# Staging the per-head G evacuation through compact tiles spread by DMA, and splitting the LayerNorm scale chain on GpSimd

A Trainium2 kernel in raw Bass, reviewed for correctness before it was run.

## The reference

~~~python
import numpy as np
import jax
import jax.numpy as jnp
def _softmax(x, axis=-1):
    return jax.nn.softmax(x, axis=axis)
def _gelu(x):
    return jax.nn.gelu(x, approximate=True)
def _silu(x):
    return jax.nn.silu(x)
def _sigmoid(x):
    return jax.nn.sigmoid(x)
def _layernorm(x, axis=-1, eps=1e-05):
    m = jnp.mean(x, axis=axis, keepdims=True)
    v = jnp.var(x, axis=axis, keepdims=True)
    return (x - m) / jnp.sqrt(v + eps)
def _scatter_add(tgt, idx, src, axis=0):
    return tgt.at[idx].add(src)
def _segment_sum(src, seg, n):
    return jax.ops.segment_sum(src, seg, n)
kernel_name = 'mk_audio_tower_d1_tok_audfeat256_r4_a49ae5'
def setup_inputs(seed: int=0):
    np.random.seed(seed)
    _w = jnp.asarray
    def _rec_inputs():
        import jax
        import jax.numpy as jnp
        _rk = jax.random.key(seed)
        x = jax.random.uniform(jax.random.fold_in(_rk, 1), (32, 4, 250), jnp.float32, 0.0, 0.999986)
        return x
    x = _rec_inputs()
    def _L0_tok_setup():
        import jax, jax.numpy as jnp
        import numpy as np
        T = 8
        key = jax.random.key(seed)
        ks = jax.random.split(key, 9)
        bs, dims, L, d = (16, 4, 512, 64)
        x = jax.random.uniform(ks[0], (bs, dims, L), dtype=jnp.float32)
        s_in = 1.0 / np.sqrt(dims)
        s_d = 1.0 / np.sqrt(d)
        W1 = jax.random.uniform(ks[1], (d, dims), minval=-s_in, maxval=s_in, dtype=jnp.float32)
        b1 = jax.random.uniform(ks[2], (d,), minval=-s_in, maxval=s_in, dtype=jnp.float32)
        W2 = jax.random.uniform(ks[3], (d, d), minval=-s_d, maxval=s_d, dtype=jnp.float32)
        b2 = jax.random.uniform(ks[4], (d,), minval=-s_d, maxval=s_d, dtype=jnp.float32)
        W3 = jax.random.uniform(ks[5], (d, dims), minval=-s_in, maxval=s_in, dtype=jnp.float32)
        b3 = jax.random.uniform(ks[6], (d,), minval=-s_in, maxval=s_in, dtype=jnp.float32)
        W4 = jax.random.uniform(ks[7], (d, d), minval=-s_d, maxval=s_d, dtype=jnp.float32)
        b4 = jax.random.uniform(ks[8], (d,), minval=-s_d, maxval=s_d, dtype=jnp.float32)
        return dict(x=x, W1=W1, b1=b1, W2=W2, b2=b2, W3=W3, b3=b3, W4=W4, b4=b4)
    _L0_tok_all = _L0_tok_setup()
    _L0_tok_in = {k: v for k, v in _L0_tok_all.items() if k in ('W1', 'b1', 'W2', 'b2', 'W3', 'b3', 'W4', 'b4')}
    del _L0_tok_all
    def _L0_attn_setup():
        import jax, jax.numpy as jnp
        import numpy as np
        EPS = 1e-05
        def _ln(x, scale):
            mu = jnp.mean(x, axis=-1, keepdims=True)
            var = jnp.var(x, axis=-1, keepdims=True)
            return (x - mu) / jnp.sqrt(var + EPS) * scale
        key = jax.random.key(seed)
        k = jax.random.split(key, 8)
        B, S, E, H = (4, 512, 64, 8)
        n_layer = 12
        x = jax.random.normal(k[0], (B, S, E), dtype=jnp.float32)
        e = jax.random.normal(k[1], (B, S, E), dtype=jnp.float32)
        p = jax.random.normal(k[2], (S, E), dtype=jnp.float32)
        W_q = 0.02 * jax.random.normal(k[3], (H, E, E), dtype=jnp.float32)
        W_k = 0.02 * jax.random.normal(k[4], (H, E, E), dtype=jnp.float32)
        W_v = 0.02 * jax.random.normal(k[5], (H, E, E), dtype=jnp.float32)
        W_o = 0.02 / np.sqrt(2 * n_layer) * jax.random.normal(k[6], (E, H * E), dtype=jnp.float32)
        gamma = jnp.ones((1, H, 1, 1), dtype=jnp.float32)
        ln_scale = jnp.ones((E,), dtype=jnp.float32)
        return {'x': x, 'e': e, 'p': p, 'ln_scale': ln_scale, 'W_q': W_q, 'W_k': W_k, 'W_v': W_v, 'W_o': W_o, 'gamma': gamma}
    _L0_attn_all = _L0_attn_setup()
    _L0_attn_in = {k: v for k, v in _L0_attn_all.items() if k in ('e', 'p', 'ln_scale', 'W_q', 'W_k', 'W_v', 'W_o', 'gamma')}
    del _L0_attn_all
    def _L0_ffn_setup():
        import jax, jax.numpy as jnp
        import numpy as np
        B, S, H, F, E, K = (8, 1024, 64, 128, 16, 2)
        EPS = 1e-05
        key = jax.random.key(seed)
        ks = jax.random.split(key, 9)
        sc = 0.02
        return {'x': jax.random.normal(ks[0], (B, S, H), dtype=jnp.float32), 'gate_w': jax.random.normal(ks[1], (H, E), dtype=jnp.float32) * sc, 'gate_b': jnp.zeros((E,), dtype=jnp.float32), 'w1': jax.random.normal(ks[2], (E, H, F), dtype=jnp.float32) * sc, 'b1': jnp.zeros((E, F), dtype=jnp.float32), 'w2': jax.random.normal(ks[3], (E, F, H), dtype=jnp.float32) * sc, 'b2': jnp.zeros((E, H), dtype=jnp.float32), 'gamma': jnp.ones((H,), dtype=jnp.float32), 'beta': jnp.zeros((H,), dtype=jnp.float32)}
    _L0_ffn_all = _L0_ffn_setup()
    _L0_ffn_in = {k: v for k, v in _L0_ffn_all.items() if k in ('gate_w', 'gate_b', 'w1', 'b1', 'w2', 'b2', 'gamma', 'beta')}
    del _L0_ffn_all
    return {'x': x, 'L0_tok_W1': _L0_tok_in['W1'], 'L0_tok_b1': _L0_tok_in['b1'], 'L0_tok_W2': _L0_tok_in['W2'], 'L0_tok_b2': _L0_tok_in['b2'], 'L0_tok_W3': _L0_tok_in['W3'], 'L0_tok_b3': _L0_tok_in['b3'], 'L0_tok_W4': _L0_tok_in['W4'], 'L0_tok_b4': _L0_tok_in['b4'], 'L0_attn_e': _L0_attn_in['e'], 'L0_attn_p': _L0_attn_in['p'], 'L0_attn_ln_scale': _L0_attn_in['ln_scale'], 'L0_attn_W_q': _L0_attn_in['W_q'], 'L0_attn_W_k': _L0_attn_in['W_k'], 'L0_attn_W_v': _L0_attn_in['W_v'], 'L0_attn_W_o': _L0_attn_in['W_o'], 'L0_attn_gamma': _L0_attn_in['gamma'], 'L0_ffn_gate_w': _L0_ffn_in['gate_w'], 'L0_ffn_gate_b': _L0_ffn_in['gate_b'], 'L0_ffn_w1': _L0_ffn_in['w1'], 'L0_ffn_b1': _L0_ffn_in['b1'], 'L0_ffn_w2': _L0_ffn_in['w2'], 'L0_ffn_b2': _L0_ffn_in['b2'], 'L0_ffn_gamma': _L0_ffn_in['gamma'], 'L0_ffn_beta': _L0_ffn_in['beta']}
def reference(x, L0_tok_W1, L0_tok_b1, L0_tok_W2, L0_tok_b2, L0_tok_W3, L0_tok_b3, L0_tok_W4, L0_tok_b4, L0_attn_e, L0_attn_p, L0_attn_ln_scale, L0_attn_W_q, L0_attn_W_k, L0_attn_W_v, L0_attn_W_o, L0_attn_gamma, L0_ffn_gate_w, L0_ffn_gate_b, L0_ffn_w1, L0_ffn_b1, L0_ffn_w2, L0_ffn_b2, L0_ffn_gamma, L0_ffn_beta):
    import jax
    import jax.numpy as jnp
    def _L0_tok_ref(x, W1, b1, W2, b2, W3, b3, W4, b4):
        import jax, jax.numpy as jnp
        import numpy as np
        T = 8
        a = jnp.einsum('bdl,od->blo', x, W1) + b1
        bs, L, d = a.shape
        zcol = jnp.zeros((bs, 1, d), a.dtype)
        shift_r = lambda v: jnp.concatenate([zcol, v[:, :-1]], axis=1)
        shift_l = lambda v: jnp.concatenate([v[:, 1:], zcol], axis=1)
        up = jnp.zeros_like(a)
        down = jnp.zeros_like(a)
        for _ in range(T):
            up = jax.nn.relu(a + shift_r(up) @ W2.T + b2)
            down = jax.nn.relu(a + shift_l(down) @ W2.T + b2)
        c = jnp.einsum('bdl,od->blo', x, W3) + b3
        miu = jax.nn.relu(c + (shift_r(up) @ W4.T + b4) + (shift_l(down) @ W4.T + b4))
        return miu
    def _L0_attn_ref(x, e, p, ln_scale, W_q, W_k, W_v, W_o, gamma):
        import jax, jax.numpy as jnp
        import numpy as np
        EPS = 1e-05
        def _ln(x, scale):
            mu = jnp.mean(x, axis=-1, keepdims=True)
            var = jnp.var(x, axis=-1, keepdims=True)
            return (x - mu) / jnp.sqrt(var + EPS) * scale
        B, S, E = x.shape
        H = W_q.shape[0]
        xn = _ln(x, ln_scale)
        Q = jnp.einsum('bse,hef->bhsf', xn, W_q)
        K = jnp.einsum('bse,hef->bhsf', xn, W_k)
        V = jnp.einsum('bse,hef->bhsf', xn, W_v)
        q2 = jnp.sum(Q * Q, axis=-1)[..., :, None]
        k2 = jnp.sum(K * K, axis=-1)[..., None, :]
        qk = jnp.einsum('bhsf,bhtf->bhst', Q, K)
        sqdist = jnp.maximum(q2 + k2 - 2.0 * qk, 0.0)
        scores = jnp.exp(-gamma * sqdist)
        out = jnp.einsum('bhst,bhtf->bhsf', scores, V)
        out = out.transpose(0, 2, 1, 3).reshape(B, S, H * E)
        return out @ W_o.T
    def _L0_ffn_ref(x, gate_w, gate_b, w1, b1, w2, b2, gamma, beta):
        import jax, jax.numpy as jnp
        import numpy as np
        B, S, H, F, E, K = (8, 1024, 64, 128, 16, 2)
        EPS = 1e-05
        gate_logits = x @ gate_w + gate_b
        topk_vals, topk_idx = jax.lax.top_k(gate_logits, K)
        topk_w = jax.nn.softmax(topk_vals, axis=-1)
        h = jax.nn.relu(jnp.einsum('bsh,ehf->bsef', x, w1) + b1)
        expert_out = jnp.einsum('bsef,efh->bseh', h, w2) + b2
        sel = jnp.take_along_axis(expert_out, topk_idx[:, :, :, None], axis=2)
        moe = jnp.sum(topk_w[..., None] * sel, axis=2)
        y = x + moe
        mu = jnp.mean(y, axis=-1, keepdims=True)
        var = jnp.var(y, axis=-1, keepdims=True)
        return (y - mu) / jnp.sqrt(var + EPS) * gamma + beta
    h = _L0_tok_ref(x, L0_tok_W1, L0_tok_b1, L0_tok_W2, L0_tok_b2, L0_tok_W3, L0_tok_b3, L0_tok_W4, L0_tok_b4)
    h = h + _L0_attn_ref(_layernorm(h, axis=-1), L0_attn_e, L0_attn_p, L0_attn_ln_scale, L0_attn_W_q, L0_attn_W_k, L0_attn_W_v, L0_attn_W_o, L0_attn_gamma)
    h = h + _L0_ffn_ref(_layernorm(h, axis=-1), L0_ffn_gate_w, L0_ffn_gate_b, L0_ffn_w1, L0_ffn_b1, L0_ffn_w2, L0_ffn_b2, L0_ffn_gamma, L0_ffn_beta)
    return h
_drawn_inputs = setup_inputs
def setup_inputs(seed=0):
    import zlib
    import numpy as np
    out = dict(_drawn_inputs(seed))
    spreads = {'L0_attn_ln_scale': (1.0, 0.2),
     'L0_attn_gamma': (1.0, 0.2),
     'L0_ffn_gate_b': (0.0, 0.1),
     'L0_ffn_b1': (0.0, 0.8),
     'L0_ffn_b2': (0.0, 0.1),
     'L0_ffn_gamma': (1.0, 0.2),
     'L0_ffn_beta': (0.0, 0.1)}
    factors = {'L0_ffn_w1': 5.306, 'L0_ffn_w2': 3.525}
    for name, (base, spread) in spreads.items():
        noise = np.random.default_rng([zlib.crc32(name.encode()), seed]).standard_normal(out[name].shape)
        drawn = base * np.exp(spread * noise) if base else spread * noise
        out[name] = jnp.asarray(drawn.astype(out[name].dtype))
    for name, factor in factors.items():
        out[name] = (out[name] * factor).astype(out[name].dtype)
    return out
~~~

## The kernel before

This version passed the check below.

Parts that the change does not touch are left out, as marked.

~~~python
from contextlib import ExitStack
import numpy as np
import concourse.bass as bass
from concourse import mybir
ALU = mybir.AluOpType
ACT = mybir.ActivationFunctionType
AX = mybir.AxisListType
F32 = mybir.dt.float32
F32R = mybir.dt.float32r
BF16 = mybir.dt.bfloat16
ds = bass.ds
B, D_IN, L = 32, 4, 250
D = 64
H = 8
E = 16
F = 128
G = 16
R = 128 // E
STEPS = 8
T = L // 2
PAIRS = B // 2
C = 2 * L
CH = 4
NCHUNK = PAIRS * CH
LANES = 4
ROUNDS = 2
LP = PAIRS // (ROUNDS * LANES)
EPS = 1e-5
BIG = 3.0e38
PARTS = 3
XROWS = PARTS * PARTS * D_IN
AROWS = XROWS + PARTS
HALF = 64
XK = HALF + AROWS
ONES2 = 1.0019378662109375
Q_ROW, ONE_ROW, K_ROW, S_ROWS = 64, 80, 96, 112
C_IDENT = 0
C_W1, C_W2, C_MS1, C_MS2 = 128, 129, 130, 131
C_IND = 132
C_II = C_IND + H
C_COLS = C_II + D
def constants():
# ... lines 43 to 53 left out
    c[:, C_II:C_II + D] = np.tile(np.eye(D), (2, 1))
    for h in range(H):
        c[K_ROW + h, C_IND + h] = 1.0
        c[K_ROW + H + h, C_IND + h] = 1.0
    return c
def build(nc, cst, xin, xparts, acws, w24, wqT, wkT, wvT, woT, wq, wk, gam, lns,
          gw, gb, w1, b1, w2, b2, fg, fb, out):
    with ExitStack() as ctx:
        def sb(name, shape, dt=F32):
            return ctx.enter_context(nc.sbuf_tensor(name, shape, dt))
        def sem(name):
            return ctx.enter_context(nc.semaphore(name))
        def f32(ap):
            return ap.bitcast(F32)
        bank = [ctx.enter_context(nc.psum_tensor(f"bank{i}", [128, 512], F32)) for i in range(8)]
        c_sb = sb("c_sb", [128, C_COLS])
# ... lines 70 to 93 left out
        s1 = [sb(f"s1_{j}", [128, C], F32R) for j in range(2)]
        m2 = [sb(f"m2_{j}", [S_ROWS, H, C], F32R) for j in range(2)]
        qk = sb("qk", [T, CH, 2, H])
        qkw = sb("qkw", [T, CH, S_ROWS])
# ... lines 98 to 104 left out
        cxn = [sb(f"cxn_{j}", [T, CH, 2, D]) for j in range(4)]
        cs1 = [sb(f"cs1_{j}", [128, C]) for j in range(3)]
        def phase(*tensors):
            with ExitStack() as scope:
                return [[scope.enter_context(nc.sbuf_tensor(f"{name}{j}", shape, dt)) for j in range(n)]
                        for name, n, shape, dt in tensors]
        (x_in,), (x_res,), (x_part,), (wqv_sb,), (wko_sb,), (wraw,), (b1m,), (b2p,), (awt,), (awr,), (xa,), st_a, st_b, sh0, sh1, \
            miu, (xw,) = phase(
            ("x_in", 1, [128, 2, L], F32), ("x_res", 1, [128, 2, L], F32), ("x_part", 1, [128, 2, PARTS, L], BF16),
            ("wqv_sb", 1, [128, H, D], F32), ("wko_sb", 1, [128, H, 64], F32),
            ("wraw", 1, [128, 4, H * D], F32), ("b1m", 1, [128, G], F32), ("b2p", 1, [128, G, D], F32),
            ("awt", 1, [XK, 3, 2, D], F32), ("awr", 1, [XK, 2, 2, D], BF16),
            ("xa", 1, [128, PAIRS * C], BF16),
            ("st_a", LANES, [128, 2, L + 1], F32), ("st_b", LANES, [128, 2, L + 1], F32),
            ("sh0_", LANES, [128, 2, L], F32), ("sh1_", LANES, [128, 2, L], F32), ("miu", LANES, [128, C], F32),
            ("xw", 1, [128, PAIRS // 2 * C], BF16))
        m1e, ue, s2e, sq, sq2, m1o, uo, s2o, prob, y_att = phase(
            ("m1e", 1, [128, H, C], F32R), ("ue", 1, [T, CH, H * D], F32), ("s2e", 1, [S_ROWS, C], F32R),
            ("sq", 2, [T, H, D], F32), ("sq2_", 2, [T, H, D // 2], F32),
            ("m1o", 1, [128, H, C], F32R), ("uo", 1, [T, CH, H * D], F32), ("s2o", 1, [S_ROWS, C], F32R),
            ("prob", PROBS, [T, 2, 2, L], F32), ("y_att", 2, [128, L], F32))
        m1, u_sb, s2 = m1e + m1o, ue + uo, s2e + s2o
        relu_sb, gated, (y_moe,), (y_low,), (y_high,), (yt,), (yh,), (stats2,), (yz,), (res,), (y_fg,), (h_fb,), (res_last,), \
            wb = phase(
            ("relu", 3, [128, C], F32), ("gated", 8, [128, C], F32), ("y_moe", 1, [128, C], F32), ("y_low", 1, [128, C], F32),
            ("y_high", 1, [128, C], F32),
            ("yt", 1, [T, CH, D], F32), ("yh", 1, [T, CH, D], F32), ("stats2_", 1, [T, CH, 6], F32),
            ("yz", 1, [T, 3, CH, D], F32), ("res", 1, [T, CH, D], F32),
            ("y_fg", 1, [T, CH, D], F32), ("h_fb", 1, [T, CH, D], F32), ("res_last", 1, [T, CH, D], F32),
            ("wb", 2, [128, C], F32))
        ld_w, ld_s, ld_a, ld_b = sem("ld_w"), sem("ld_s"), sem("ld_a"), sem("ld_b")
        s_prep = sem("s_prep")
        s_prepg = sem("s_prepg")
        s_wprod = sem("s_wprod")
        a_xin, a_split, a_scr, a_table = sem("a_xin"), sem("a_split"), sem("a_scr"), sem("a_table")
        a_ones = sem("a_ones")
        a_xa = [sem(f"a_xa{i}") for i in range(ROUNDS)]
        a_xw = [sem(f"a_xw{i}") for i in range(ROUNDS)]
        a_mm, a_sa, a_sb, a_c, a_miu, a_t, a_h = (
            [sem(f"{n}{j}") for j in range(LANES)] for n in ("a_mm", "a_sa", "a_sb", "a_c", "a_miu", "a_t", "a_h"))
        b_ln, b_inv, b_hc, b_z, b_xn, b_sum = (sem(n) for n in ("b_ln", "b_inv", "b_hc", "b_z", "b_xn", "b_sum"))
        c_hfb, c_yfg, c_last = sem("c_hfb"), sem("c_yfg"), sem("c_last")
        b_xt, b_rnd, b_s1 = sem("b_xt"), sem("b_rnd"), sem("b_s1")
        b_pj, b_ev, b_red, b_gl = (sem(n) for n in ("b_pj", "b_ev", "b_red", "b_gl"))
        b_dup = [sem(f"b_dup{u}") for u in range(4)]
        b_qkw, b_qt, b_rnd2, b_s2, b_row = (sem(n) for n in ("b_qkw", "b_qt", "b_rnd2", "b_s2", "b_row"))
        b_sc, b_exp, b_cap, b_pv = sem("b_sc"), sem("b_exp"), sem("b_cap"), sem("b_pv")
        b_y, b_f, b_half, b_res = sem("b_y"), sem("b_f"), sem("b_half"), sem("b_res")
        c_ln, c_hn, c_xt, c_s1, c_lg, c_gate, c_e, c_wt, c_wbs = (
            sem(n) for n in ("c_ln", "c_hn", "c_xt", "c_s1", "c_lg", "c_gate", "c_e", "c_wt", "c_wbs"))
        c_up, c_relu, c_gated, c_gatep, c_dn = (sem(n) for n in ("c_up", "c_relu", "c_gated", "c_gatep", "c_dn"))
        c_inv, c_yz, c_yl, c_yh, c_y, c_f, c_yt, c_fin, c_gres, c_pout, c_out, c_half = (
            sem(n) for n in ("c_inv", "c_yz", "c_yl", "c_yh", "c_y", "c_f", "c_yt", "c_fin", "c_gres", "c_pout", "c_out", "c_half"))
        def full(t):
            return t[tuple(slice(None) for _ in t.shape)]
        def gate_count(p, n):
            first = min(n, 13) + max(0, n - 16)
            return n if p == 0 else GATE + (p - 1) * (GATE - 3) + first
        def wait(eng, s, value):
            if not (isinstance(value, int) and value <= 0):
                eng.wait_ge(s, value)
        W_LOADS = [(wqv_sb[0:64, :, :], wqT), (wko_sb[0:64, :, :], wkT),
                   (wqv_sb[64:128, :, :], wvT), (wko_sb[64:128, :, :], woT)]
        S_LOADS = [(c_sb, cst), (acws_sb, acws)]
        A_LOADS = [(w24_sb, w24), (gam_sb, gam)]
        B_LOADS = [(wraw[:, 0, :], wq), (wraw[:, 1, :], wk), (lns_sb, lns), (gw_sb, gw), (gb_sb, gb),
# ... lines 171 to 174 left out
        def first_step(p):
            return p == 1
        def lane_step(t):
            return t % LANES, t // LANES
        def units_at(t):
            return [(k, s) for k, (at, s) in enumerate(FIRST_UNITS) if at == t]
        def lane_out(j):
            return bank[2 * j + 1][0:T, :].rearrange("p (c a d) -> p a c d", c=CH, a=2)
        def tokens_a(j, i):
            return h_all[:, 2 * LANES * CH * i:2 * LANES * CH * (i + 1), :]\
                .rearrange("p (a k c) d -> p a k c d", a=2, k=LANES)[:, :, j, :, :]
        def is_g(k):
            return k >= 8 and k % 2 == 0
        def unit_bank(k):
            return bank[2 + UNIT_BANKS[k]]
        def units(v):
            return range(0) if v == 0 else range(3 * (v - 1), 3 * v) if v < 3 else range(2 * v, 2 * v + 2)
        def valid(q):
            return 0 <= q < PAIRS
        def wait_read(eng, q, g):
            n_act = sum(k <= g for k in ACT_GROUPS)
            if g in ACT_GROUPS:
                wait(eng, c_relu, len(ACT_GROUPS) * q + n_act)
            else:
                wait(eng, c_gated, (G - len(ACT_GROUPS)) * q + g + 1 - n_act)
        def wait_gated(eng, q, g):
            if g in ACT_GROUPS:
                wait(eng, c_gatep, len(ACT_GROUPS) * q + sum(k <= g for k in ACT_GROUPS))
            else:
                wait_read(eng, q, g)
        def up_bank(g):
            return bank[4 + g % 4]
        def replicate(eng, dst, half, rev, p0, n, s, d0):
            cols = slice(p0 * C, (p0 + n) * C)
            src = xparts[rev, :, :].rearrange("p (d c) -> (p d) c", d=D_IN)[:, cols]
            eng.dma_start(dst[half:half + XROWS, d0 * C:(d0 + n) * C],
                          src.unsqueeze(1).to_broadcast([PARTS * D_IN, PARTS, n * C])).then_inc(s, 16)
        def replicas(eng, i, halves):
            for half in halves:
                replicate(eng, xa, half, 1 if half else 0, 2 * LANES * i, 2 * LANES, a_xa[i], 2 * LANES * i)
            for half in halves:
                replicate(eng, xw, half, 0 if half else 1, 2 * LANES * i + LANES, LANES, a_xw[i], LANES * i)
        def wait_scratch(eng):
            eng.wait_ge(a_scr, 16 * PARTS)
            eng.wait_ge(s_prepg, PREP_GX)
            eng.wait_ge(a_ones, 1)
        block = ctx.enter_context(nc.Block())
        @block.sync
        def _(sp):
            sp.dma_start(x_in[:, :, :], xin[:, :, :]).then_inc(a_xin, 16)
            for part in range(PARTS):
                sp.wait_ge(a_split, SPLIT[part])
                sp.dma_start(xparts[:, part, :].rearrange("r (q l) -> q r l", q=128), x_part[:, :, part, :])\
                    .then_inc(a_scr, 16)
            wait_scratch(sp)
            for i in range(ROUNDS):
                replicas(sp, i, (0, HALF) if i else (0,))
                if i == 0:
                    for dst, src in B_LOADS:
                        sp.dma_start(full(dst), full(src)).then_inc(ld_b, 16)
            def duplicate(p, j, u):
                sp.wait_ge(b_ev, 16 * p + 9 + 2 * u)
                for a in range(2):
                    sp.dma_start(f32(m1[j][64 - 64 * a:128 - 64 * a, 2 * u + a, :]),
                                 f32(m1[j][64 * a:64 * a + 64, 2 * u + a, :])).then_inc(b_dup[u], 16)
            def step_b(p, j, old2, old, new, ln):
                if new:
                    duplicate(p, j, 0)
                    duplicate(p, j, 1)
                    sp.wait_ge(b_s2, p + 1)
                    wait(sp, b_sc, 16 * (p - 1))
                    for k in range(2):
                        sp.dma_start(f32(m2[j][ONE_ROW + k:ONE_ROW + k + 1, :, :]),
                                     f32(s2[j][Q_ROW + k * H:Q_ROW + (k + 1) * H, :])).then_inc(b_row, 16)
                    duplicate(p, j, 2)
                    duplicate(p, j, 3)
            steps(step_b, 0)
            for i in range(PAIRS):
                if i < PAIRS - 1:
                    sp.wait_ge(c_pout, i + 1)
                else:
                    sp.wait_ge(c_last, 1)
                src = res if i < PAIRS - 1 else res_last
                sp.dma_start(out[ds(i * 2, 2), :, :].rearrange("b (k t) d -> t (b k) d", k=2), src[:, :, :])\
                    .then_inc(c_out, 16)
            sp.wait_ge(c_out, 16 * PAIRS)
        @block.gpsimd
        def _(gp):
# ... lines 263 to 276 left out
            for j in range(2):
                done(gp.memset(f32(m2[j][64:96, :, :]), 0.0))
            done(gp.memset(qkw[:, :, :], 0.0))
            done(gp.memset(eps[:, :], EPS))
# ... lines 281 to 289 left out
            for j in range(2):
                done(gp.tensor_copy(m2[j][K_ROW:S_ROWS, :, :],
                                    c_sb[K_ROW:S_ROWS, C_IND:C_IND + H].unsqueeze(2).to_broadcast([2 * H, H, C])))
            gp.wait_ge(s_prep, PREP_W)
            for q, src in ((0, 0), (1, 1), (2, 3)):
                done(gp.tensor_copy(wqku_hi[:, q, :], wraw[:, src, :]))
            done(gp.tensor_copy(wg_hi[:, :], wraw[:, 2, :]))
            for q, src in ((0, 0), (1, 1), (2, 3)):
                done(gp.tensor_tensor(wqku_lo[:, q, :], wraw[:, src, :], f32(wqku_hi[:, q, :]), ALU.subtract))
            done(gp.tensor_tensor(wg_lo[:, :], wraw[:, 2, :], f32(wg_hi[:, :]), ALU.subtract))
            done(gp.tensor_scalar(nb1[:, :], b1_sb[:, :], -1.0, None, ALU.mult))
            done(gp.tensor_copy(b1m[:, :], b1_sb[:, :]))
# ... lines 302 to 304 left out
            for n in (8, 4, 2, 1):
                done(gp.tensor_tensor(b2p[:, 0:n, :], b2p[:, 0:n, :], b2p[:, n:2 * n, :], ALU.add))
            done(gp.tensor_scalar(b2f[:, :], b2raw[:, :], 1.0 / R, None, ALU.mult))
            done(gp.tensor_tensor(b2f[:, :], b2f[:, :], b2p[:, 0, :], ALU.add))
            assert count[0] == PREP_G
            lns4 = lns_sb[:, :].unsqueeze(1).unsqueeze(1).to_broadcast([T, CH, 2, D])
            gneg4 = gneg[0:T, :].unsqueeze(1).unsqueeze(1).to_broadcast([T, CH, 2, H])
            def wide(t):
                return t.unsqueeze(2).to_broadcast([T, CH, D])
            def centred(p, s_out):
                gp.tensor_tensor(hc[:, :, :], h_all[:, ds(p * CH, CH), :], wide(aggr[:, :, 0]), ALU.subtract)\
                    .then_inc(s_out, 1)
            def b_scales(p):
                n = 7 * p
                gp.wait_ge(b_ln, 2 * p + 2)
                var = aggr[:, :, 1]
                gp.tensor_tensor(inv[:, 0, :], var, eps[:, :], ALU.add).then_inc(b_inv, 1)
                gp.wait_ge(b_inv, n + 1)
                gp.tensor_tensor(inv[:, 1, :], inv[:, 0, :], mhalf[:, :], ALU.pow).then_inc(b_inv, 1)
                gp.wait_ge(b_inv, n + 2)
                gp.tensor_tensor(inv[:, 2, :], var, inv[:, 1, :], ALU.mult).then_inc(b_inv, 1)
                gp.wait_ge(b_inv, n + 3)
                gp.tensor_tensor(inv[:, 3, :], inv[:, 2, :], inv[:, 1, :], ALU.mult).then_inc(b_inv, 1)
                gp.wait_ge(b_inv, n + 4)
                gp.tensor_tensor(inv[:, 4, :], inv[:, 3, :], eps[:, :], ALU.add).then_inc(b_inv, 1)
                gp.wait_ge(b_inv, n + 5)
                gp.tensor_tensor(inv[:, 5, :], inv[:, 4, :], mhalf[:, :], ALU.pow).then_inc(b_inv, 1)
                gp.wait_ge(b_inv, n + 6)
                gp.tensor_tensor(inv[:, 6, :], inv[:, 1, :], inv[:, 5, :], ALU.mult).then_inc(b_inv, 1)
                gp.wait_ge(b_inv, n + 7)
                centred(p, b_hc)
                gp.wait_ge(b_hc, p + 1)
                gp.tensor_tensor(z[:, :, :], hc[:, :, :], wide(inv[:, 6, :]), ALU.mult).then_inc(b_z, 1)
                gp.wait_ge(b_z, p + 1)
                wait(gp, b_xt, p)
                gp.tensor_tensor(xn[:, :, :, :], z[:, :, :].unsqueeze(2).to_broadcast([T, CH, 2, D]),
                                 lns4, ALU.mult).then_inc(b_xn, 1)
            def step_b(p, j, old2, old, new, ln):
                if p == 0:
                    b_scales(0)
                if new:
                    for k in range(8):
                        q = k % 2
                        gp.wait_ge(b_ev, 16 * p + k + 1)
                        wait(gp, b_red, 8 * p + k - 1)
                        gp.tensor_tensor(sq2[q][:, :, :], sq[q][:, :, 0:D // 2], sq[q][:, :, D // 2:D], ALU.add)\
                            .then_inc(b_sum, 1)
                    gp.wait_ge(b_red, 8 * p + 8)
                    wait(gp, b_qt, p)
                    gp.tensor_tensor(
                        qkw[:, :, Q_ROW:Q_ROW + 2 * H].rearrange("p c (a h) -> p c a h", a=2),
                        qk[:, :, 0, :].unsqueeze(2).to_broadcast([T, CH, 2, H]), gneg4, ALU.mult).then_inc(b_qkw, 1)
                    gp.tensor_tensor(
                        qkw[:, :, K_ROW:K_ROW + 2 * H].rearrange("p c (a h) -> p c a h", a=2),
                        qk[:, :, 1, :].unsqueeze(2).to_broadcast([T, CH, 2, H]), gneg4, ALU.mult).then_inc(b_qkw, 1)
                if ln:
                    b_scales(p + 1)
            steps(step_b, 0)
            def c_scales(q):
                if valid(q):
                    gp.wait_ge(c_ln, 2 * q + 2)
                if valid(q - 4):
                    gp.wait_ge(c_fin, 2 * (q - 4) + 2)
                wait(gp, c_hn, min(q, PAIRS))
                wait(gp, c_yz, q - 4)
                if q - 4 == PAIRS - 1:
                    gp.tensor_tensor(cvar[:, 1, :], cagg[:, 1, :, 1], eps2[:, 1, :], ALU.add).then_inc(c_inv, 1)
                    gp.wait_ge(c_inv, 3 * q + 1)
                    gp.tensor_tensor(cinv[:, 1, :], cvar[:, 1, :], mhalf2[:, 1, :], ALU.pow).then_inc(c_inv, 1)
                    return
                gp.tensor_scalar(cneg[:, :, :], cagg[:, :, :, 0], -1.0, None, ALU.mult)
                gp.tensor_tensor(cvar[:, :, :], cagg[:, :, :, 1], eps2[:, :, :], ALU.add).then_inc(c_inv, 1)
# ... lines 377 to 423 left out
        def _(act):
            for dst, src in S_LOADS:
                act.dma_start(full(dst), full(src)).then_inc(ld_s, 16)
            for dst, src in W_LOADS:
                act.dma_start(full(dst), full(src)).then_inc(ld_w, 16)
            for dst, src in A_LOADS:
                act.dma_start(full(dst), full(src)).then_inc(ld_a, 16)
            act.wait_ge(a_table, 1)
            act.activation(spare2[:, :], spare[:, :], ACT.Relu)
# ... lines 433 to 444 left out
            def body_a(i):
# ... lines 446 to 454 left out
                for j in range(1, LANES, 2):
                    act.wait_ge(a_t[j], i + 1)
                    act.activation(tokens_a(j, i), lane_out(j), ACT.Copy).then_inc(a_h[j], 1)
            def round_b(p, j):
                act.wait_ge(b_xt, p + 1)
                wait(act, b_s1, p)
                act.activation(rnd1[:, :], bank[0][:, 0:C], ACT.Copy).then_inc(b_rnd, 1)
                wait(act, b_sc, 16 * (p - 1))
                act.activation(s2[j][0:64, :], bank[0][0:64, 0:C], ACT.Copy).then_inc(b_rnd, 1)
            def round_rows(p):
                act.wait_ge(b_qt, p + 1)
                wait(act, b_s2, p)
                act.activation(rnd2[64:S_ROWS, :], bank[0][64:S_ROWS, 0:C], ACT.Copy).then_inc(b_rnd2, 1)
            def unit(p, j, k, src):
                act.wait_ge(b_pj, 16 * p + k + 1)
                if is_g(k):
                    wait(act, b_sc, 16 * (p - 1))
                    for a in range(2):
                        last = act.activation(m1[j][64 * a:64 * a + 64, k - 8 + a, :],
                                              src[64 * a:64 * a + 64, 0:C], ACT.Copy)
                    last.then_inc(b_ev, 1)
                elif k < 8:
                    wait(act, b_sum, 8 * p + k - 1)
                    act.activation(sq[k % 2][:, :, :], src[0:T, :].rearrange("p (h d) -> p h d", h=H), ACT.Square)\
                        .then_inc(b_ev, 1)
                else:
                    wait(act, b_pv, 8 * (p - 1))
                    act.activation(u_sb[j][:, (k - 8) // 2, :], src[0:T, :], ACT.Copy).then_inc(b_ev, 1)
            def first_pair(t):
                if t == FIRST_TOKENS:
                    act.wait_ge(s_prepg, PREP_G)
                    act.wait_ge(b_xt, 1)
                    act.activation(rnd1[:, :], bank[0][:, 0:C], ACT.Copy).then_inc(b_rnd, 1)
                    act.wait_ge(b_rnd, 1)
                    act.activation(s2[0][0:64, :], f32(rnd1[0:64, :]), ACT.Copy).then_inc(b_rnd, 1)
                for k, s in units_at(t):
                    unit(0, 0, k, bank[2 * lane_step(s)[0]])
# ... lines 492 to 497 left out
            def evac_y(p, b):
                act.wait_ge(b_pv, 8 * p + 4 * b + 4)
                wait(act, b_f, p)
                act.activation(y_att[b][:, :], bank[1][:, 0:L], ACT.Copy).then_inc(b_y, 1)
            def step_b(p, j, old2, old, new, ln):
                def exps(v, c):
                    n = 2 * v + c
                    n += 16 * (p - 1)
                    act.wait_ge(b_sc, n + 1)
                    wait(act, b_pv, 8 * (p - 1) + v - 3)
                    act.activation(prob[v % PROBS][:, :, c, :], bank[5 + n % 3][0:T, 0:C].rearrange("p (h l) -> p h l", h=2),
                                   ACT.Exp).then_inc(b_exp, 1)
                for v in range(8):
# ... lines 511 to 529 left out
            def start_c(v):
# ... lines 531 to 540 left out
                if v == 7:
                    token_weights(0)
            def step_b_tail(p, j, old2, old, new, ln):
                if p == PAIRS + 1:
                    evac_y(p - 2, 1)
                else:
                    step_b(p, j, old2, old, new, ln)
            def tokens_c(q):
                act.wait_ge(c_xt, q + 1)
                act.activation(cs1[q % 3][:, :], bank[2][:, 0:C], ACT.Copy).then_inc(c_s1, 1)
            def normed(q):
                act.wait_ge(c_inv, 3 * q + 3)
# ... lines 553 to 572 left out
            def token_weights(p):
                act.wait_ge(c_wt, p + 1)
                wait(act, c_gated, (G - len(ACT_GROUPS)) * (p - 1))
                wait(act, c_gatep, len(ACT_GROUPS) * (p - 1))
                act.activation(wb[p % 2][:, :], bank[3][:, 0:C], ACT.Copy).then_inc(c_wbs, 1)
            def slot_c(p, v):
                q = p - 1
                if v == 3 and valid(p - 2):
                    act.wait_ge(c_dn, 8 * (p - 2) + 8)
                    wait(act, c_y, p - 2)
                    act.activation(y_low[:, :], bank[0][:, 0:C], ACT.Copy).then_inc(c_yl, 1)
                    if p - 2 < PAIRS - 1:
                        act.activation(y_high[:, :], bank[1][:, 0:C], ACT.Copy).then_inc(c_yh, 1)
                if v == 4 and valid(p):
                    gate_weights(p)
# ... lines 588 to 607 left out
        def _(dve):
# ... lines 609 to 617 left out
            dve.wait_ge(a_split, 1)
            dve.tensor_tensor(x_res[:, :, :], x_in[:, :, :], x_part[:, :, 0, :], ALU.subtract).then_inc(a_split, 1)
            dve.wait_ge(a_split, 2)
            dve.tensor_copy(x_part[:, :, 1, :], x_res[:, :, :]).then_inc(a_split, 1)
            dve.wait_ge(a_split, 3)
            dve.tensor_tensor(x_part[:, :, 2, :], x_res[:, :, :], x_part[:, :, 1, :], ALU.subtract).then_inc(a_split, 1)
            dve.wait_ge(ld_s, 16 * len(S_LOADS))
            dve.tensor_tensor(awt[:, 0, 0, :], acws_sb[0:XK, 0, :], acws_sb[0:XK, 1, :], ALU.add)
# ... lines 626 to 682 left out
            def stack_b(p, j):
                dve.wait_ge(b_rnd, 2 * p + (2 if p else 1))
                wait(dve, b_sc, 16 * (p - 1))
                dve.scalar_tensor_tensor(s1[j][:, :], f32(rnd1[:, :]), c_sb[:, C_MS1:C_MS1 + 1],
                                         bank[0][:, 0:C], ALU.mult, ALU.add).then_inc(b_s1, 1)
            def stack_rows(p, j):
                dve.wait_ge(b_rnd2, p + 1)
                dve.scalar_tensor_tensor(s2[j][64:S_ROWS, :], f32(rnd2[64:S_ROWS, :]),
                                         c_sb[64:S_ROWS, C_MS2:C_MS2 + 1], bank[0][64:S_ROWS, 0:C],
                                         ALU.mult, ALU.add).then_inc(b_s2, 1)
            def square_sum(p, n):
                if n == 0:
                    wait(dve, b_qkw, 2 * p)
                dve.wait_ge(b_sum, 8 * p + n + 1)
                dve.tensor_reduce(qk[:, n // 2, n % 2, :], sq2[n % 2][:, :, :], AX.X, ALU.add).then_inc(b_red, 1)
            def low_part(p, j, k, src):
                dve.wait_ge(b_ev, 16 * p + k + 1)
                for a in range(2):
                    rows, h = slice(64 * a, 64 * a + 64), k - 8 + a
                    last = dve.tensor_tensor(m2[j][0:64, h, :], src[rows, 0:C], f32(m1[j][rows, h, :]), ALU.subtract)
                last.then_inc(b_gl, 1)
            def first_pair(t):
                if t == FIRST_NORM:
                    dve.wait_ge(a_h[0], 1)
                    norm(0, b_ln)
                if t == FIRST_TOKENS:
                    stack_b(0, 0)
                for k, s in units_at(t - 2):
                    if k < 8:
                        square_sum(0, k)
                for k, s in units_at(t - 1):
                    if is_g(k):
                        low_part(0, 0, k, bank[2 * lane_step(s)[0]])
                if t == FIRST_ROWS:
# ... lines 717 to 727 left out
            def residual(p, k):
                rows = h_all[:, ds(p * CH, CH), :]
                part = bank[0][0:T, :].rearrange("p (c a d) -> p c a d", c=CH, a=2)[:, :, k, :]
                if k == 0:
                    dve.wait_ge(b_f, p + 1)
                    dve.tensor_tensor(z2[:, :, :], part, rows, ALU.add).then_inc(b_half, 1)
                else:
                    dve.wait_ge(b_half, p + 1)
                    dve.tensor_tensor(rows, part, z2[:, :, :], ALU.add).then_inc(b_res, 1)
            def step_b(p, j, old2, old, new, ln):
                def caps(v, hh):
                    h = (2 * v + hh) % H
                    dve.wait_ge(b_exp, 16 * (p - 1) + 2 * v + 2)
                    part = prob[v % PROBS][:, hh, :, :]
                    dve.tensor_scalar(part, part, cap_hi[0:T, h:h + 1], cap_lo[0:T, h:h + 1], ALU.min, ALU.max)\
                        .then_inc(b_cap, 1)
                def unit(k):
                    if 2 <= k < 10:
                        square_sum(p, k - 2)
                    if is_g(k):
                        low_part(p, j, k, unit_bank(k))
                if p == PAIRS - 1:
# ... lines 750 to 783 left out
            def c_aggr(q):
# ... lines 785 to 788 left out
                last.then_inc(c_ln, 1)
            def step_b_tail(p, j, old2, old, new, ln):
                if p == PAIRS + 1:
                    pass
# ... lines 793 to 886 left out
            GATE_AT = {2: (0,), 3: (1, 2, 3), 4: (4, 5, 6), 5: (7, 8, 9), 6: (10, 11), 7: (12, 16), 8: (17,)}
# ... lines 888 to 918 left out
        def _(pe):
# ... lines 920 to 946 left out
            def bank_free(j, i, k):
# ... lines 948 to 952 left out
                for n, (t, s) in enumerate(FIRST_UNITS):
                    if i == ROUNDS - 1 and s == held:
                        if is_g(n):
                            pe.wait_ge(b_gl, (n - 8) // 2 + 1)
                        else:
                            pe.wait_ge(b_ev, n + 1)
            def step_a(j, i, k):
                bank_free(j, i, k)
# ... lines 961 to 1016 left out
            def project(j, k, dst):
                c, q = (k // 2, k % 2) if k < 8 else ((k - 8) // 2, 2)
                for hi_lo, first in ((0, True), (1, False)):
                    if not is_g(k):
                        w = (wqku_hi, wqku_lo)[hi_lo]
                        last = pe.matmul(dst[0:T, :], s1[j][:, c * T:(c + 1) * T], w[:, q, :],
# ... lines 1023 to 1028 left out
            def first_pair(t):
                def emptied(s):
                    lane, step = lane_step(s)
                    pe.wait_ge(a_sa[lane], (ROUNDS - 1) * STEPS + step + 1)
                    return lane
                if t == FIRST_TOKENS:
                    emptied(t - 1)
# ... lines 1036 to 1046 left out
            def products(p, v, jj, hh):
                b = v // 4
                pe.wait_ge(b_cap, 16 * p + 2 * v + hh + 1)
                if hh == 0:
                    if v == 0:
                        pe.wait_ge(b_ev, 16 * (p + 1))
                    if v % 4 == 0:
                        wait(pe, b_y, 2 * p + b)
                h = (2 * v + hh) % H
                for c in range(2):
                    last = pe.matmul(bank[1][64 * c:64 * c + 64, 0:L], u_sb[jj][:, 2 * b + c, h * D:(h + 1) * D],
                                     prob[v % PROBS][:, hh, c, :], start=h == 0, stop=h == H - 1)
                if hh == 1:
                    last.then_inc(b_pv, 1)
            def fold_b(p):
                pe.wait_ge(b_y, 2 * p + 2)
                for c in range(CH):
                    last = pe.transpose(bank[0][0:T, c * 128:(c + 1) * 128],
                                        y_att[c // 2][:, (c % 2) * T:(c % 2 + 1) * T], ident)
                last.then_inc(b_f, 1)
            def step_b(p, j, old2, old, new, ln):
                o = 1 - j
                def scores(v, c):
                    b, hp, n = v // 4, v % 4, 16 * (p - 1) + 2 * v + c
                    wait(pe, b_exp, n - 2)
                    if v < 4 and c == 0:
                        pe.wait_ge(b_gl, 4 * (p - 1) + hp + 1)
                        pe.wait_ge(b_dup[hp], 32 * p)
                    cols = slice((2 * b + c) * T, (2 * b + c + 1) * T)
                    ps = bank[5 + n % 3][0:T, 0:C].rearrange("p (h l) -> p h l", h=2)
                    pe.matmul(ps, s1[o][:, cols], m1[o][:, 2 * hp:2 * hp + 2, b * L:(b + 1) * L],
                              start=True, stop=False)
                    pe.matmul(ps, s2[o][:, cols], m2[o][:, 2 * hp:2 * hp + 2, b * L:(b + 1) * L],
                              start=False, stop=True).then_inc(b_sc, 1)
                def unit(k):
                    held = [n for n in range(k) if UNIT_BANKS[n] == UNIT_BANKS[k]]
                    if not held:
                        wait(pe, b_ev, 16 * p)
                        wait(pe, b_gl, 4 * p)
                    elif is_g(held[-1]):
                        pe.wait_ge(b_gl, 4 * p + (held[-1] - 8) // 2 + 1)
                    else:
                        pe.wait_ge(b_ev, 16 * p + held[-1] + 1)
                    if k == 0:
                        pe.wait_ge(b_s1, p + 1)
# ... lines 1092 to 1122 left out
            def start_c(v):
                if v == 1:
                    pe.wait_ge(b_ev, 16 * PAIRS)
                    pe.wait_ge(b_gl, 4 * PAIRS)
                    tokens_c(0)
                if v == 2:
# ... lines 1129 to 1131 left out
                if v == 7:
                    weights_c(0)
            def step_b_tail(p, j, old2, old, new, ln):
                if p == PAIRS + 1:
                    for n in (6, 7):
                        for hh in range(2):
                            products(p - 2, n, j, hh)
                else:
                    step_b(p, j, old2, old, new, ln)
            LO, HI = slice(0, 64), slice(64, 128)
            def up(q, v):
# ... lines 1143 to 1222 left out
SPLIT = (1, 3, 4)
FIRST_NORM, FIRST_TOKENS, FIRST_ROWS, SECOND_NORM = 0, 9, 21, 17
FIRST_UNITS = ((11, 9), (11, 10), (13, 11), (13, 12), (15, 13), (15, 14), (17, 15), (17, 16),
               (18, 17), (19, 18), (20, 19), (22, 21), (23, 22), (24, 23), (25, 24), (26, 25))
UNIT_BANKS = (0, 1, 2, 0, 1, 2, 0, 1, 0, 2, 1, 2, 0, 2, 1, 2)
PREP_A = 5
PREP_W = 8
PREP_GX = 1
PREP_GA = PREP_GX + 6 * LANES
PREP_G = PREP_GA + 36
GATE_D = 9
PROBS = 4
ACT_GROUPS = (1, 4, 6, 9, 12, 14)
GATE = 18
def kernel(**inputs):
    import concourse.bacc as bacc
    from concourse.bass_utils import run_bass_kernel_spmd
    def a(name):
        return np.asarray(inputs[name])
    def rows(x, n):
        return np.broadcast_to(x[None], (n,) + x.shape)
    def stacked(w, bias, halves):
        o = np.zeros((128, D), np.float32)
        for r in range(halves):
            if w is not None:
                o[r * HALF:r * HALF + XROWS] = np.tile(np.repeat(w.T, PARTS, axis=0), (PARTS, 1))
# ... lines 1249 to 1256 left out
    arrays = {
# ... lines 1258 to 1261 left out
        "w24": np.stack([np.tile(W2T, (2, 1)), np.tile(W4T, (2, 1))], axis=1),
# ... lines 1263 to 1266 left out
        "wq": np.tile(w_q.transpose(1, 0, 2).reshape(D, H * D), (2, 1)),
        "wk": np.tile(w_k.transpose(1, 0, 2).reshape(D, H * D), (2, 1)),
# ... lines 1269 to 1272 left out
        "w1": np.tile(w1.transpose(1, 2, 0, 3).reshape(D, G, 128), (2, 1, 1)),
# ... lines 1274 to 1281 left out
    for name, v in arrays.items():
        v = np.ascontiguousarray(v)
        ins[f"in_{name}"] = v
        args[name] = nc.dram_tensor(f"in_{name}", v.shape, mybir.dt.from_np(v.dtype), kind="ExternalInput").ap()
    out = nc.dram_tensor("out", (B, L, D), F32, kind="ExternalOutput").ap()
    xparts = nc.dram_tensor("xparts", (2, PARTS, D_IN * B * L), BF16, kind="Internal").ap()
# ... lines 1288 to 1291 left out
~~~

## The change

For every pair after the first, ScalarE evacuates a G unit with one 128-partition copy into a two-slot staging tile. VectorE forms the low part in a second two-slot tile, and SyncE DMAs place both parts in `m1` and `m2`. This replaces half-height ScalarE and VectorE instructions with full-height ones and moves the wait on the scores to the SyncE queue. The high-part staging tile reuses `cs1`, which the FFN phase needs only later. On GpSimd the scale chain is cut in two, so its first four steps for the next pair run before the `qkw` products.

~~~diff
--- before.py
+++ after.py
@@ -117,14 +117,15 @@
             ("xa", 1, [128, PAIRS * C], BF16),
             ("st_a", LANES, [128, 2, L + 1], F32), ("st_b", LANES, [128, 2, L + 1], F32),
             ("sh0_", LANES, [128, 2, L], F32), ("sh1_", LANES, [128, 2, L], F32), ("miu", LANES, [128, C], F32),
             ("xw", 1, [128, PAIRS // 2 * C], BF16))
-        m1e, ue, s2e, sq, sq2, m1o, uo, s2o, prob, y_att = phase(
+        m1e, ue, s2e, sq, sq2, m1o, uo, s2o, prob, y_att, mlow = phase(
             ("m1e", 1, [128, H, C], F32R), ("ue", 1, [T, CH, H * D], F32), ("s2e", 1, [S_ROWS, C], F32R),
             ("sq", 2, [T, H, D], F32), ("sq2_", 2, [T, H, D // 2], F32),
             ("m1o", 1, [128, H, C], F32R), ("uo", 1, [T, CH, H * D], F32), ("s2o", 1, [S_ROWS, C], F32R),
-            ("prob", PROBS, [T, 2, 2, L], F32), ("y_att", 2, [128, L], F32))
+            ("prob", PROBS, [T, 2, 2, L], F32), ("y_att", 2, [128, L], F32), ("mlow", 2, [128, C], F32R))
         m1, u_sb, s2 = m1e + m1o, ue + uo, s2e + s2o
+        mtop = [cs1[j].bitcast(F32R) for j in range(2)]
         relu_sb, gated, (y_moe,), (y_low,), (y_high,), (yt,), (yh,), (stats2,), (yz,), (res,), (y_fg,), (h_fb,), (res_last,), \
             wb = phase(
             ("relu", 3, [128, C], F32), ("gated", 8, [128, C], F32), ("y_moe", 1, [128, C], F32), ("y_low", 1, [128, C], F32),
             ("y_high", 1, [128, C], F32),
@@ -146,8 +147,9 @@
         c_hfb, c_yfg, c_last = sem("c_hfb"), sem("c_yfg"), sem("c_last")
         b_xt, b_rnd, b_s1 = sem("b_xt"), sem("b_rnd"), sem("b_s1")
         b_pj, b_ev, b_red, b_gl = (sem(n) for n in ("b_pj", "b_ev", "b_red", "b_gl"))
         b_dup = [sem(f"b_dup{u}") for u in range(4)]
+        b_low = [sem(f"b_low{u}") for u in range(4)]
         b_qkw, b_qt, b_rnd2, b_s2, b_row = (sem(n) for n in ("b_qkw", "b_qt", "b_rnd2", "b_s2", "b_row"))
         b_sc, b_exp, b_cap, b_pv = sem("b_sc"), sem("b_exp"), sem("b_cap"), sem("b_pv")
         b_y, b_f, b_half, b_res = sem("b_y"), sem("b_f"), sem("b_half"), sem("b_res")
         c_ln, c_hn, c_xt, c_s1, c_lg, c_gate, c_e, c_wt, c_wbs = (
@@ -217,8 +219,20 @@
         def wait_scratch(eng):
             eng.wait_ge(a_scr, 16 * PARTS)
             eng.wait_ge(s_prepg, PREP_GX)
             eng.wait_ge(a_ones, 1)
+        def spread_count(p):
+            return 32 + 64 * p
+        def wait_spread(eng, p, u):
+            if u >= 2:
+                eng.wait_ge(b_dup[u - 2], spread_count(p))
+            elif p > 1:
+                eng.wait_ge(b_dup[u + 2], spread_count(p - 1))
+        def wait_low(eng, p, u):
+            if u >= 2:
+                eng.wait_ge(b_low[u - 2], 32 * p)
+            elif p > 1:
+                eng.wait_ge(b_low[u + 2], 32 * (p - 1))
         block = ctx.enter_context(nc.Block())
         @block.sync
         def _(sp):
             sp.dma_start(x_in[:, :, :], xin[:, :, :]).then_inc(a_xin, 16)
@@ -231,9 +245,23 @@
                 replicas(sp, i, (0, HALF) if i else (0,))
                 if i == 0:
                     for dst, src in B_LOADS:
                         sp.dma_start(full(dst), full(src)).then_inc(ld_b, 16)
+            def spread(p, j, u):
+                sp.wait_ge(b_ev, 16 * p + 9 + 2 * u)
+                wait(sp, b_sc, 16 * (p - 1))
+                for a in range(2):
+                    for rows in (slice(0, 64), slice(64, 128)):
+                        sp.dma_start(f32(m1[j][rows, 2 * u + a, :]), f32(mtop[u % 2][64 * a:64 * a + 64, :]))\
+                            .then_inc(b_dup[u], 16)
+                sp.wait_ge(b_gl, 4 * p + u + 1)
+                for a in range(2):
+                    sp.dma_start(f32(m2[j][0:64, 2 * u + a, :]), f32(mlow[u % 2][64 * a:64 * a + 64, :]))\
+                        .then_inc(b_low[u], 16)
             def duplicate(p, j, u):
+                if p > 0:
+                    spread(p, j, u)
+                    return
                 sp.wait_ge(b_ev, 16 * p + 9 + 2 * u)
                 for a in range(2):
                     sp.dma_start(f32(m1[j][64 - 64 * a:128 - 64 * a, 2 * u + a, :]),
                                  f32(m1[j][64 * a:64 * a + 64, 2 * u + a, :])).then_inc(b_dup[u], 16)
@@ -313,9 +341,9 @@
                 return t.unsqueeze(2).to_broadcast([T, CH, D])
             def centred(p, s_out):
                 gp.tensor_tensor(hc[:, :, :], h_all[:, ds(p * CH, CH), :], wide(aggr[:, :, 0]), ALU.subtract)\
                     .then_inc(s_out, 1)
-            def b_scales(p):
+            def first_scales(p):
                 n = 7 * p
                 gp.wait_ge(b_ln, 2 * p + 2)
                 var = aggr[:, :, 1]
                 gp.tensor_tensor(inv[:, 0, :], var, eps[:, :], ALU.add).then_inc(b_inv, 1)
@@ -324,8 +352,10 @@
                 gp.wait_ge(b_inv, n + 2)
                 gp.tensor_tensor(inv[:, 2, :], var, inv[:, 1, :], ALU.mult).then_inc(b_inv, 1)
                 gp.wait_ge(b_inv, n + 3)
                 gp.tensor_tensor(inv[:, 3, :], inv[:, 2, :], inv[:, 1, :], ALU.mult).then_inc(b_inv, 1)
+            def second_scales(p):
+                n = 7 * p
                 gp.wait_ge(b_inv, n + 4)
                 gp.tensor_tensor(inv[:, 4, :], inv[:, 3, :], eps[:, :], ALU.add).then_inc(b_inv, 1)
                 gp.wait_ge(b_inv, n + 5)
                 gp.tensor_tensor(inv[:, 5, :], inv[:, 4, :], mhalf[:, :], ALU.pow).then_inc(b_inv, 1)
@@ -340,16 +370,19 @@
                 gp.tensor_tensor(xn[:, :, :, :], z[:, :, :].unsqueeze(2).to_broadcast([T, CH, 2, D]),
                                  lns4, ALU.mult).then_inc(b_xn, 1)
             def step_b(p, j, old2, old, new, ln):
                 if p == 0:
-                    b_scales(0)
+                    first_scales(0)
+                    second_scales(0)
                 if new:
                     for k in range(8):
                         q = k % 2
                         gp.wait_ge(b_ev, 16 * p + k + 1)
                         wait(gp, b_red, 8 * p + k - 1)
                         gp.tensor_tensor(sq2[q][:, :, :], sq[q][:, :, 0:D // 2], sq[q][:, :, D // 2:D], ALU.add)\
                             .then_inc(b_sum, 1)
+                    if ln:
+                        first_scales(p + 1)
                     gp.wait_ge(b_red, 8 * p + 8)
                     wait(gp, b_qt, p)
                     gp.tensor_tensor(
                         qkw[:, :, Q_ROW:Q_ROW + 2 * H].rearrange("p c (a h) -> p c a h", a=2),
@@ -357,9 +390,9 @@
                     gp.tensor_tensor(
                         qkw[:, :, K_ROW:K_ROW + 2 * H].rearrange("p c (a h) -> p c a h", a=2),
                         qk[:, :, 1, :].unsqueeze(2).to_broadcast([T, CH, 2, H]), gneg4, ALU.mult).then_inc(b_qkw, 1)
                 if ln:
-                    b_scales(p + 1)
+                    second_scales(p + 1)
             steps(step_b, 0)
             def c_scales(q):
                 if valid(q):
                     gp.wait_ge(c_ln, 2 * q + 2)
@@ -466,10 +499,14 @@
                 wait(act, b_s2, p)
                 act.activation(rnd2[64:S_ROWS, :], bank[0][64:S_ROWS, 0:C], ACT.Copy).then_inc(b_rnd2, 1)
             def unit(p, j, k, src):
                 act.wait_ge(b_pj, 16 * p + k + 1)
-                if is_g(k):
-                    wait(act, b_sc, 16 * (p - 1))
+                if is_g(k) and p > 0:
+                    u = (k - 8) // 2
+                    wait_spread(act, p, u)
+                    act.wait_ge(b_gl, 4 * p + u - 1)
+                    act.activation(mtop[u % 2][:, :], src[:, 0:C], ACT.Copy).then_inc(b_ev, 1)
+                elif is_g(k):
                     for a in range(2):
                         last = act.activation(m1[j][64 * a:64 * a + 64, k - 8 + a, :],
                                               src[64 * a:64 * a + 64, 0:C], ACT.Copy)
                     last.then_inc(b_ev, 1)
@@ -696,8 +733,14 @@
                 dve.wait_ge(b_sum, 8 * p + n + 1)
                 dve.tensor_reduce(qk[:, n // 2, n % 2, :], sq2[n % 2][:, :, :], AX.X, ALU.add).then_inc(b_red, 1)
             def low_part(p, j, k, src):
                 dve.wait_ge(b_ev, 16 * p + k + 1)
+                if p > 0:
+                    u = (k - 8) // 2
+                    wait_low(dve, p, u)
+                    dve.tensor_tensor(mlow[u % 2][:, :], src[:, 0:C], f32(mtop[u % 2][:, :]), ALU.subtract)\
+                        .then_inc(b_gl, 1)
+                    return
                 for a in range(2):
                     rows, h = slice(64 * a, 64 * a + 64), k - 8 + a
                     last = dve.tensor_tensor(m2[j][0:64, h, :], src[rows, 0:C], f32(m1[j][rows, h, :]), ALU.subtract)
                 last.then_inc(b_gl, 1)
@@ -1069,10 +1112,13 @@
                 def scores(v, c):
                     b, hp, n = v // 4, v % 4, 16 * (p - 1) + 2 * v + c
                     wait(pe, b_exp, n - 2)
                     if v < 4 and c == 0:
-                        pe.wait_ge(b_gl, 4 * (p - 1) + hp + 1)
-                        pe.wait_ge(b_dup[hp], 32 * p)
+                        pe.wait_ge(b_dup[hp], spread_count(p - 1))
+                        if p == 1:
+                            pe.wait_ge(b_gl, hp + 1)
+                        else:
+                            pe.wait_ge(b_low[hp], 32 * (p - 1))
                     cols = slice((2 * b + c) * T, (2 * b + c + 1) * T)
                     ps = bank[5 + n % 3][0:T, 0:C].rearrange("p (h l) -> p h l", h=2)
                     pe.matmul(ps, s1[o][:, cols], m1[o][:, 2 * hp:2 * hp + 2, b * L:(b + 1) * L],
                               start=True, stop=False)
~~~

## The check

The check is the build for the chip, then a run in the instruction-level simulator with its race detector on. The run must end, and the outputs must be finite and agree with the reference within bounds. The ways it can end:

A. it passes
B. a data race: two accesses to the same memory (SBUF, PSUM or DRAM) that nothing orders, a PSUM bank conflict among them
C. a semaphore race: a wait that different increments can meet, or an increment or clear that is not ordered with a wait and can change what the wait sees
D. deadlock or hang: instructions wait on each other for ever, whether the build finds the cycle, the simulator stops, or the run times out
E. NaN or inf turns up in an output or on the way
F. wrong values: finite, but they differ from the reference by more than the check allows
G. a read of memory that was never written or still holds another tile's data, or an access out of bounds
H. the build refuses the kernel: no space, an operand or instruction that the hardware rules do not allow, or a check of the builder such as low-precision accumulation
I. the chip stops the program with an error

## The review, before the run

**Counts.** `spread` issues four DMAs on `b_dup[u]`, 64 per pair, after pair 0's 32. So `spread_count(p) = 32 + 64 * p` is right, and `scores` waits for `spread_count(p - 1)`. `b_low[u]` gains 32 per pair from pair 1, which matches `32 * (p - 1)`. At `p == 1` PE waits on `b_gl` instead, since pair 0 still writes `m2` from VectorE.

**Mixed increments on one semaphore.** `units(4)` starts with unit 8. If the hidden PE loop issues scores before units, `scores(3, 0)` has waited on all four `b_dup`/`b_low` of pair p-1 by then. Pair p's DMAs follow `b_ev` of unit 8, so they cannot satisfy the older wait. Safe.

**`mtop` inside phase B.** Before slot `u % 2` is rewritten, ScalarE waits for the DMAs (`wait_spread`) and for VectorE's read (`4 * p + u - 1`, the count after unit u-2). At u=0 that is 4p-1, pair p-1's u=2. Safe.

**`mlow`.** VectorE waits on `b_low` of the slot's last use, and SyncE waits `b_gl >= 4p+u+1` before reading. The tile lies at about 76.5–80.5 KB, over `miu[1..3]`. PE reads those before pair 1, and reuse of the lane banks should wait on `a_h`. Phase three ends near 41 KB and phase one is larger than phase two, so neither overlap nor space is a problem.

**`m1`/`m2` reuse.** The wait `b_sc >= 16(p-1)` moved to `spread` and covers the scores of pair p-2. Safe.

**Layout and rounding.** Rows 64a..64a+63 go to head 2u+a, as before. The staging tiles are F32R and the DMAs copy bits through F32 views, as the old duplicates did.

**Deadlock.** ScalarE's u=2,3 need spreads 0,1, which SyncE issues before its `b_s2` wait. ScalarE's new `b_gl` waits are already implied by PE's bank waits. `first_scales(p+1)` now waits on `b_ln` before `qkw`, so VectorE's `norm(p+1)` must not depend on `stack_rows(p)`. For pair 0 the norm is at t=17 and the rows at t=21. Later steps are hidden but probably similar.

**Build.** `cs1[j].bitcast(F32R)` is called on a tensor rather than on a slice as elsewhere, which is a small risk.

**Least trusted place: the handover of `cs1[0]`.** `mtop[0]` is `cs1[0]`, and its last use is pair 15, u=2.

The next writer is ScalarE's `tokens_c(0)`, `act.activation(cs1[q % 3][:, :], ...)`, which waits only `c_xt >= 1`. PE raises `c_xt` in `start_c` at v == 1, after waiting `b_ev >= 256` and `b_gl >= 64`.

- `b_ev` 256 says the evacuations ended; ScalarE's u=3 waited on `b_dup[1]`, not `b_dup[2]`.
- `b_gl` 64 covers VectorE's reads; its u=3 waited on `b_low[1]`.
- Only PE's `scores(2, 0)` of step 16 waits on `b_dup[2]`, and that belongs to v == 2.

If ScalarE runs `tokens_c(0)` in its v == 1 slot, nothing orders its write after the DMA reads of the same bytes. `token_weights(0)` shares v == 7 with PE's `weights_c(0)`, so the same-slot pattern suggests v == 1 here too. A position after `exps(2, 0)` would close the gap. The old code never touched `cs1` in this phase, so `start_c` needed no such wait, and the change adds none. `cs1[1]` is safe if `tokens_c(1)` comes after all the scores of step 16.

Before this DMA, SyncE also waits on `b_s2` and issues the row DMAs, so spread 2 is late in the step. Timing would usually hide the overlap, but a detector that follows semaphores would report it.

Chances: A 33, B 51, C 3, D 5, E 1, F 2, G 1, H 4, I 0.
Forecast: B

## The result

The version failed with a data race.

~~~text
RaceCondition: Single-core race (core 0)
WRITE(cs1_0) without proper synchronization with prior op READ(cs1_0) that updates b_dup2 to 960, but this WRITE only waited on b_dup2 >= 928. The prior op is SDMA packets on HWDGE queue of SP (qSPDynamicHW) engines 0,1,2,3,4,5,6,7,8,9,10,11,12,13,14,15 (#410 on engine 0).
Prior Instruction I-674 :  SP DMACopy out=[dt.float32@m1o0_set+258000:[[4000, 64], [1, 500]]] in=[dt.float32@cs1_0_set:[[500, 64], [1, 500]]] queue=qSPDynamicHW mode=Copy oob_is_err=True cce_op=AluOpType.bypass single_packet=False ant_dge_precooked=False  update:S[b_dup2]+=16
Current Instruction I-4294 : ACT Activation wait:S[c_xt]>=1 out=[dt.float32@cs1_0_set:[[500, 128], [1, 500]]] in=[dt.float32@bank2_set:[[512, 128], [1, 500]], 0, 1, 0] func=ActivationFunctionType.Copy  update:S[c_s1]++1
~~~

## The repair

A later version passed the same check. Against the failing version:

~~~diff
--- before.py
+++ after.py
@@ -578,18 +578,20 @@
                 if v == 7:
                     token_weights(0)
             def step_b_tail(p, j, old2, old, new, ln):
                 if p == PAIRS + 1:
                     evac_y(p - 2, 1)
                 else:
                     step_b(p, j, old2, old, new, ln)
             def tokens_c(q):
                 act.wait_ge(c_xt, q + 1)
+                if q < 2:
+                    act.wait_ge(b_dup[q + 2], spread_count(PAIRS - 1))
                 act.activation(cs1[q % 3][:, :], bank[2][:, 0:C], ACT.Copy).then_inc(c_s1, 1)
             def normed(q):
                 act.wait_ge(c_inv, 3 * q + 3)
                 wait(act, c_xt, q)
                 wait(act, c_half, q - 3)
                 for c in range(CH):
                     last = act.activation(cxn[q % 4][:, c, :, :], h_all[:, q * CH + c, :].unsqueeze(1).to_broadcast([T, 2, D]),
                                           ACT.Identity, bias=cnb[:, 0, c:c + 1], scale=cinv[:, 0, c:c + 1])
                 last.then_inc(c_hn, 1)
~~~

## Why

**Where the fault comes from.** The change takes two of the three `cs1` tiles as staging in phase B: `mtop = [cs1[j].bitcast(F32R) for j in range(2)]`. From then on `cs1[0]` has a DMA reader, in `spread`: `sp.dma_start(f32(m1[j][rows, 2 * u + a, :]), f32(mtop[u % 2][64 * a:64 * a + 64, :]))`. The signal that such a read has ended is `.then_inc(b_dup[u], 16)`. The next phase's writer of that tile, `tokens_c`, was left as it was. It waits `act.wait_ge(c_xt, q + 1)` and writes `cs1[q % 3]`.

**Arithmetic.** Slot 0 is used by u = 0 and u = 2, so its last use is u = 2 of pair 15. After pair 14, `b_dup[2]` stands at `spread_count(14)` = 32 + 64·14 = 928. Pair 15 adds four increments of 16: 944, 960, 976, 992.

The second of the four has a = 0 and rows 64–127, with head 2·2 + 0 = 4. Its offset in `m1` is 64·4000 + 4·500 = 258000. That is the prior instruction in the message, `out=[dt.float32@m1o0_set+258000:...]`, which updates `b_dup2` to 960. `m1o` fits because 15 is odd.

**Why the detector says 928.** For u = 0 of pair 15, ScalarE calls `wait_spread`, which waits `b_dup[2]` at `spread_count(14)`, so 928. For u = 2 and u = 3 it waits on `b_dup[0]` and `b_dup[1]`. No wait in `unit` covers the DMAs of the slot's last use, because pair 15 has no successor there.

The current instruction carries `wait:S[c_xt]>=1` and writes `cs1_0`, so it is `tokens_c(0)`. PE's `start_c` at v == 1 waits `b_ev` and `b_gl` before its `tokens_c(0)`. These cover the evacuations and VectorE's reads, but not the DMA reads of u = 2. PE's own wait for 992 is in `scores(2, 0)` of step 16, and the message shows that the raise of `c_xt` did not carry it.

**The repair.** The line that removes the reported fault is `act.wait_ge(b_dup[q + 2], spread_count(PAIRS - 1))`, under `if q < 2:`. For q = 0 it waits `b_dup[2]` at 992. That is the final value of the semaphore and needs all four DMAs of pair 15, so the write comes after every read. This cures the race and does not merely silence the check.

For q = 1 the line does the same for `cs1[1]`, whose last use is u = 3, through `b_dup[3]`. `cs1[2]` is never staging, and later writes of `cs1[0]` and `cs1[1]` follow these waits on ScalarE. The wait closes no cycle visible in the printed code: the waits of `spread(15, 1, 2)` before its four DMAs, and the `b_s2` wait before it, do not depend on `tokens_c(0)`. The later version passed.

The new `mlow` tile, the `b_low` semaphores and the split of `b_scales` have no part in this fault, and the repair leaves them alone.

**Not settled.** No run shows whether `cs1[1]` also raced without the q = 1 wait, since the printed message reports one pair of accesses. The message names the DMA that ends at 960; the other three also lie above 928, and why this one was named is not shown. It is not shown whether any staged bytes were in fact overwritten.

## On a chip

It could do harm: if ScalarE wrote the tokens while a DMA was still reading `cs1[0]`, heads 4 or 5 of `m1` for the last pair could receive FFN tokens in place of some staged values, with nothing in the printed code to stop it. The Trainium skill, page "Trainium Architecture — The Big Picture", calls unsynchronised concurrent access to one memory a real hazard. Whether the timing on a chip would ever make the two overlap is not shown.

## The review in hindsight

The review was right on both the letter and the place. What decided it was following the staging tile past its last use: "its last use is pair 15, u=2", signalled when `b_dup[2]` reaches 992. It then went through the waits before `tokens_c(0)` one by one and found that neither `b_ev` 256 nor `b_gl` 64 carries that value.

It could have gone one step further. It did not say what ScalarE does know of `b_dup[2]`, although `wait_spread` for u = 0 of pair 15 gives 928, the number in the tool's message. Its remark "Timing would usually hide the overlap" rests on nothing shown. It called `cs1[1]` safe only on a condition about lines left out above. The repair guards that tile too, and no run shows whether it had to.

## What to carry to other kernels

When a change lends an existing buffer to an earlier phase, list every new reader of that buffer and go to the first write in the phase that owns it. That write must be ordered after the completion of every read of the lent buffer, DMA reads included. Waits inside the loop that hold a refill until the earlier reads have ended do not cover the last use of a slot, because the last has no successor there to wait for it. A semaphore that shows a tile was filled, or read by one engine, does not by itself say that a DMA reading it has ended.
